# A change to a kernel

A Trainium2 kernel in raw Bass. Each change is traced through the code before it is run; then its result is given, and at the end why.

## The inputs

The reference program's inputs, by name, type and shape:

~~~text
L0_attn_x: float32 [2, 1024, 128]
L0_attn_W_in: float32 [128, 128]
L0_attn_W_k: float32 [256, 128]
L0_attn_W_v: float32 [256, 128]
L0_attn_W_q: float32 [256, 128]
L0_attn_W_beta: float32 [256, 128]
L0_attn_b_beta: float32 [8, 32]
L0_attn_W_out: float32 [128, 256]
L0_ffn_Wqkv: float32 [6, 128, 3072]
L0_ffn_q_scale: float32 [6, 64]
L0_ffn_k_scale: float32 [6, 64]
L0_ffn_Wo: float32 [6, 1024, 128]
L0_ffn_ln_g: float32 [6, 128]
L0_ffn_ln_b: float32 [6, 128]
L0_ffn_W1: float32 [6, 128, 682]
L0_ffn_b1: float32 [6, 682]
L0_ffn_W2: float32 [6, 341, 128]
L0_ffn_b2: float32 [6, 128]
~~~

## The kernel

This version passes the check below. Parts that the changes do not touch are left out, as marked.

~~~python
from contextlib import ExitStack
from functools import partial
import numpy as np
import concourse.bass as bass
from concourse import mybir
F32 = mybir.dt.float32
I32 = mybir.dt.int32
U32 = mybir.dt.uint32
ALU = mybir.AluOpType
ACT = mybir.ActivationFunctionType
AX_X = mybir.AxisListType.X
P = 128
DIM = 128
LAYERS = 6
HEADS, DH = 16, 64
WIN = 32
INNER = HEADS * DH
PAIRS = HEADS // 2
FF = int(DIM * 4 * 2 / 3)
RH, RN = 8, 32
RG = RH * RN // P
UNROLL, BLOCK = 8, 4
FF_CUTS = [(0, 128), (128, 256), (256, FF)]
LN_EPS = 1e-5
BANK = 512
RSQRT_MAGIC = float(0x5F3759DF)
ORDER = [("turnq", 0), ("turnk", 0), ("scorea", 0), ("scoreb", 0), ("turnq", 1), ("turnk", 1), ("mask", 0),
# ... lines 28 to 34 left out
AHEAD = ("load", "q", "k", "sumsq", "norm", "cosine", "rope", "v")
RING_USES = {"turnq": 2, "turnk": 2, "q": 2, "k": 2, "pturna": 2, "pturnb": 2, "v": 2}
def ring_offsets(order):
    at, out = 0, {}
    for name, b in order:
        if name in RING_USES:
            out[name, b] = at
            at += RING_USES[name]
    return out, at
FIRST = [s for s in ORDER if s[0] in AHEAD]
RING_AT, RING_N = ring_offsets(ORDER)
RING_AT0, RING_N0 = ring_offsets(FIRST)
ARENA = 23360
def build(nc, x, tables, mask, ident_in, spread_in, W_in, W_k, W_v, W_q, W_beta, b_beta, W_out,
          Wqkv, q_scale, k_scale, Wo, ln_g, ln_b, W1, b1, W2, b2, out, layers=LAYERS, phases=2):
    B, T, _ = x.shape
    POS = T // P
    SLOTS = POS * B
    ITERS = layers * POS
    A_N, B_N = 2 * (ITERS + 1), 2 * ITERS
    X_N = SLOTS + B_N
    X_BASE = [0, X_N + SLOTS]
    R_N = RING_N0 + RING_N * ITERS
    with ExitStack() as ctx:
        def sb(name, shape, dt=F32):
            return ctx.enter_context(nc.sbuf_tensor(name, shape, dt))
        def sem(name):
            return ctx.enter_context(nc.semaphore(name))
        arena = sb("arena", [P, ARENA])
        def carver(start=0):
            at = [start]
            def cut(shape):
                n = int(np.prod(shape[1:]))
                a, at[0] = at[0], at[0] + n
                assert at[0] <= ARENA, at[0]
                v = arena[0:shape[0], a:a + n]
                if len(shape) == 2:
                    return v
                names = "abcde"[:len(shape) - 1]
                return v.rearrange(f"p ({' '.join(names)}) -> p {' '.join(names)}",
                                   **dict(zip(names[1:], shape[2:])))
            cut.at = at
            return cut
# ... lines 78 to 125 left out
        GR = B * RG
# ... lines 127 to 131 left out
        prep, loop = carver(rec.at[0]), carver(rec.at[0])
        w_raw = prep([P, 11, P])
        xT = prep([P, SLOTS * P])
        xpT = prep([P, SLOTS * P])
        kq = prep([P, SLOTS // 2, 2, RH * RN])
        ksq = prep([P, SLOTS // 2, RH * RN])
        knorm = prep([P, SLOTS // 2 * RH])
        nt_r = prep([P, 3, SLOTS // 2 * RH])
        kq_in = loop([4, 2, 2, UNROLL * GR * RN])
        sq = loop([P, BLOCK + T, GR])
        keys = loop([P, UNROLL, GR, RN + 1])
        hist = loop([P, UNROLL, GR, RN + 1])
        prod = loop([P, B, RG, RN + 1])
        nd = loop([P, B, RG])
        upd = loop([P, B, RG, RN])
        decay = loop([P, B, RG, RN])
        arg = loop([P, B, RG, RN])
        qprod = loop([P, 2, GR, RN])
        gate = carver(rec.at[0])([P, T, GR])
        ring = [ctx.enter_context(nc.psum_tensor(f"ring{j}", [P, BANK], F32)) for j in range(2)]
        psS = ctx.enter_context(nc.psum_tensor("psS", [P, 2 * BANK], F32))
        psO = ctx.enter_context(nc.psum_tensor("psO", [P, 2 * BANK], F32))
        psM = [ctx.enter_context(nc.psum_tensor(f"psM{j}", [P, BANK], F32)) for j in range(2)]
        in_x = sem("in_x")
# ... lines 156 to 173 left out
        s_read = sem("s_read")
        sub_done = sem("sub_done")
        exp_done = sem("exp_done")
        p_ready = sem("p_ready")
# ... lines 178 to 189 left out
        gate_ready = sem("gate_ready")
# ... lines 191 to 201 left out
        kn_ready = sem("kn_ready")
        kq_stored = sem("kq_stored")
        in_kq = sem("in_kq")
        k_spread = sem("k_spread")
        q_spread = sem("q_spread")
        keys_ready = sem("keys_ready")
        q_used = sem("q_used")
        sq_ready = sem("sq_ready")
        state = sem("state")
        parts = [sem(f"parts{b}") for b in range(B)]
        arg_ready = sem("arg_ready")
        rdve = sem("rdve")
        gate_r = sem("gate_r")
# ... lines 215 to 218 left out
        W_DMAS = 14
        C_DMAS = 5
        CONSTS = 8
        LINKS = {"sumsq": 4, "norm": 1 + 12, "cosine": 1, "mask": 1, "prob": 2, "var": 1 + 12}
# ... lines 223 to 230 left out
        LN_LINKS = 3 + 12
        D_N = LN_LINKS + links_n0 + links_n * ITERS
        D_BASE = [0, D_N + LN_LINKS]
        def nA(ph, i1, b):
            return i1 * 2 + (A_N * ph + b)
        def nB(ph, i, b):
            return i * 2 + (B_N * ph + b)
        def ring_base(ph, i):
            return i * RING_N + (R_N * ph + RING_N0)
        def earlier(name, step):
            return sum(s[0] == name for s in ORDER[:ORDER.index(step)])
        def loads_of(ph, l):
            return l * (16 * W_DMAS) + 16 * W_DMAS * (layers * ph + 1)
        def slot_of(i, b):
            return (i % POS) * B + b
        def par(i):
            return (i // POS) % 2
        kq_dram = nc.dram_tensor("kq_dram", [2, 4, T, GR, RN], F32, kind="Internal").ap()
        R_ITERS = T // UNROLL
        HALVES = UNROLL // BLOCK
        BCOLS = BLOCK * GR * RN
        QCOLS = GR * RN
        N_PIECES = [3, SLOTS // 4, SLOTS // 4, RG * SLOTS // 4, RG * SLOTS // 4, SLOTS]
        PIECE = [sum(N_PIECES[:n]) for n in range(len(N_PIECES) + 1)]
        R_DMAS = 8
        STORES = SLOTS // 2 * 2 * RG
        def wait_apart(eng, *waits):
            values = [(sem_, v if isinstance(v, int) else eng.snap(v)) for sem_, v in waits]
            eng.wait_ge(consts, CONSTS)
            for sem_, v in values:
                eng.wait_ge(sem_, v)
        def ffn_over(eng):
            eng.wait_ge(fin, 1)
            eng.wait_ge(rot_ready, A_N)
            eng.wait_ge(v_rest, 16 * A_N)
            eng.wait_ge(chunk_out, R_N)
        START = 1
        early = {nc.tensor: (y_done, y2_done, ub_done), nc.scalar: (oT_ready, fs_ready, keys_ready),
                 nc.vector: (s_read, p_ready, gate_ready, arg_ready)}
        block = ctx.enter_context(nc.Block())
        @block.sync
        def _(sp):
            def load_layer(l, half):
                def put(dst, src):
                    sp.dma_start(dst, src).then_inc(in_w, 16)
# ... lines 276 to 288 left out
            def v_shift(ph, i1, b, rb, first=False):
                n = nA(ph, i1, b)
                if first and ph == 0:
                    sp.wait_ge(consts, CONSTS)
                else:
                    sp.wait_ge(pv_done, nB(ph, i1 - 1, b) + 1)
                sp.dma_start(v_sh[0:WIN, b, :], v_al[P - WIN:P, b, :]).then_inc(v_edge, 16)
                sp.wait_ge(chunk_out, rb + 2)
                sp.dma_start(v_sh[WIN:P, b, :], v_al[0:P - WIN, b, :]).then_inc(v_rest, 16)
# ... lines 298 to 306 left out
            def recurrence():
                ffn_over(sp)
                sp.dma_start(w_raw[:, 0, :], W_in).then_inc(in_r, 16)
                for j, w in enumerate((W_k, W_q, W_v, W_beta)):
                    sp.dma_start(w_raw[:, 1 + 2 * j:3 + 2 * j, :], w.rearrange("(g m) d -> m g d", g=RG)).then_inc(in_r, 16)
                sp.dma_start(w_raw[:, 9:11, :], W_out.rearrange("d (g m) -> d g m", g=RG)).then_inc(in_r, 16)
                with nc.allow_non_contiguous_dma("two columns"):
                    sp.dma_start(beta_bias, b_beta.rearrange("(g h) n -> (h n) g", g=RG)).then_inc(in_r, 16)
                sp.dma_start(spread, spread_in).then_inc(in_r, 16)
                for hf in range(2):
                    sp.wait_ge(kn_ready, hf + 1)
                    for n in range(SLOTS // 2):
                        slot = hf * (SLOTS // 2) + n
                        ps, b = slot // B, slot % B
                        for a in range(2):
                            for g in range(RG):
                                sp.dma_start(kq_dram[a, :, ps * P:(ps + 1) * P, b * RG + g, :].rearrange("h t j -> t h j"),
                                             kq[:, n, a, g * P:(g + 1) * P].rearrange("t (h j) -> t h j", j=RN)
                                             ).then_inc(kq_stored, 16)
                kq_rows = kq_dram.rearrange("a h t g j -> h a (t g j)")
                def load(it):
                    sp.dma_start(kq_in[:, bass.ds(it % 2, 1), :, :].rearrange("h r a n -> h (r a) n"),
                                 kq_rows[:, :, bass.ds((it % R_ITERS) * (UNROLL * GR * RN), UNROLL * GR * RN)]).then_inc(in_kq, 16)
                sp.wait_ge(kq_stored, 16 * 2 * STORES)
                load(0)
                with sp.Fori(0, R_ITERS) as it:
                    sp.wait_ge(q_spread, it * HALVES + 1)
                    sp.wait_ge(in_kq, it * 16 + 16)
                    load(it + 1)
            for ph in range(phases):
# ... lines 337 to 342 left out
                with sp.Fori(0, layers) as l:
                    sp.wait_ge(y2_done, l * (2 * POS) + B_N * ph + START)
                    load_layer((l + 1) % layers, (l + 1) % 2)
                    with sp.Fori(0, POS) as p:
# ... lines 347 to 355 left out
        def _(pool):
            def rope(ph, i1, b, rb, first=False):
                n = nA(ph, i1, b)
                if b == 0:
                    pool.wait_ge(in_w, loads_of(ph, i1 // POS))
                    if not first:
                        pool.wait_ge(rot_ready, nA(ph, i1 - 1, 0) + 1)
                    elif ph:
                        pool.wait_ge(rot_ready, nA(ph, 0, 0))
                        pool.wait_ge(rs_ready, nA(ph, 0, 0) * 4)
                    pool.tensor_tensor(rope_tab[:, bass.ds(i1 % 2, 1)], rope_base[:, bass.ds(i1 % POS, 1)],
                                       scales[:, bass.ds(par(i1), 1)], ALU.mult).then_inc(rt_ready, 1)
                    pool.wait_ge(rt_ready, i1 + (ITERS + 1) * ph + 1)
                wait_apart(pool, (qn_ready, n + 1), *([] if first and ph == 0 and b == 0 else [(rot_ready, n)]))
                h = DH // 2
                src = qk[:, b, :].rearrange("p (t h d) -> p t h d", t=2, d=DH)
                dst = rot[:, :].rearrange("p (t h d) -> p t h d", t=2, d=DH)
                for a, z in ((0, h), (h, DH)):
                    for t in range(2):
                        tab = rope_tab[:, bass.ds(i1 % 2, 1), 2 + t, a:z].broadcast_to([P, HEADS, h])
                        pool.tensor_tensor(dst[:, t, :, a:z], src[:, t, :, h - a:DH - a], tab,
                                           ALU.mult).then_inc(rs_ready, 1)
            pool.memset(ones[:, :], 1.0).then_inc(consts, 1)
            pool.memset(kT[:, :, :, :], 0.0).then_inc(consts, 1)
            pool.memset(v_al[:, :, :], 0.0).then_inc(consts, 1)
            pool.memset(p_pad[:, :, :], 0.0).then_inc(consts, 1)
            pool.memset(xs[:, :, P:P + 2], 0.0).then_inc(consts, 1)
            pool.memset(fs[:, :, P:P + 2], 0.0).then_inc(consts, 1)
            pool.memset(mean_col[:, :], 1.0 / DIM).then_inc(consts, 1)
            pool.wait_ge(in_const, 16 * C_DMAS)
            pool.tensor_scalar(center[:, :], ident[:, :], 1.0 / DIM, None, ALU.subtract).then_inc(consts, 1)
            def recurrence():
                ffn_over(pool)
                pool.wait_ge(kq_stored, 16 * 2 * STORES)
                pool.memset(hist[:, :, :, 0:RN], 0.0).then_inc(state, 1)
                pool.memset(hist[:, :, :, RN:RN + 1], 1.0).then_inc(state, 1)
                with pool.Fori(0, R_ITERS) as it:
                    for s in range(UNROLL):
                        for b in range(B):
                            at = s * 2 + b
                            g = slice(b * RG, (b + 1) * RG)
                            wait_apart(pool, (state, it * (2 * UNROLL) + (at + 1)))
                            bt = beta[:, bass.ds(it * UNROLL + s, 1), g].rearrange("p t g -> p (t g)")
                            pool.tensor_tensor(decay[:, b, :, :], hist[:, (s - 1) % UNROLL, g, 0:RN],
                                               bt.unsqueeze(2).broadcast_to([P, RG, RN]), ALU.mult).then_inc(parts[b], 1)
            for ph in range(phases):
                if ph:
                    recurrence()
                for step in FIRST:
                    if step[0] == "cosine":
                        rope(ph, 0, step[1], 0, first=True)
                with pool.Fori(0, layers) as l:
                    with pool.Fori(0, POS) as p:
                        i = l * POS + p
                        for step in ORDER:
                            if step[0] == "cosine":
                                rope(ph, i + 1, step[1], 0)
        @block.tensor
        def _(pe):
            def ring_chunk(u, rb, c, emit):
                if not isinstance(rb, int) or rb + c >= 2:
                    pe.wait_ge(chunk_out, rb + (c - 1))
                emit(ring[(u + c) % 2]).then_inc(ring_full, 1)
            def turn(ph, i, b, rb, u, first=False, part=0):
                pe.wait_ge(rot_ready, nA(ph, i, b) + 1)
                for c in range(2):
                    def emit(bank):
                        for j in range(4):
                            at = (8 * part + 4 * c + j) * P
                            ins = pe.transpose(bank[:, j * P:(j + 1) * P], qk[:, b, at:at + P], ident[:, :])
                        return ins
                    ring_chunk(u, rb, c, emit)
# ... lines 428 to 441 left out
            def load(ph, i1, b, rb, u, first=False):
                n = nA(ph, i1, b)
                pe.wait_ge(x_copied, n + 1)
                if first:
                    pe.wait_ge(x_done, X_BASE[ph] + SLOTS)
                else:
                    pe.wait_ge(x_done, i1 * 2 + (X_BASE[ph] + SLOTS - 4 + b + 1))
                pe.transpose(psM[b][:, 0:P], xcur[:, b, :], ident[:, :]).then_inc(x_turned, 1)
            def project(ph, i1, b, rb, u, chunks, col):
                pe.wait_ge(xs_ready, nA(ph, i1, b) + 1)
                pe.wait_ge(in_w, loads_of(ph, i1 // POS))
                for c in range(chunks):
                    at = col + c * BANK
                    ring_chunk(u, rb, c, lambda bank: pe.matmul(
                        bank[:, :], xs[:, b, 0:P], wqkv[:, bass.ds(par(i1), 1), at:at + BANK], start=True, stop=True))
            def q_proj(ph, i1, b, rb, u, first=False):
                project(ph, i1, b, rb, u, 2, 0)
            def k_proj(ph, i1, b, rb, u, first=False):
                project(ph, i1, b, rb, u, 2, INNER)
            def v_proj(ph, i1, b, rb, u, first=False):
                project(ph, i1, b, rb, u, 2, 2 * INNER)
            def pturn(ph, i, b, rb, u, first=False, part=0):
                pe.wait_ge(p_ready, nB(ph, i, b) + 1 + START)
                for c in range(2):
                    def emit(bank):
                        for j in range(4):
                            ins = pe.transpose(bank[:, j * P:(j + 1) * P], p_pad[:, 8 * part + 4 * c + j, :], ident[:, :])
                        return ins
                    ring_chunk(u, rb, c, emit)
            def psO_free(ph, i, step):
                pe.wait_ge(oT_ready, nB(ph, i, 0) + earlier("pvb", step) + START)
                pe.wait_ge(gate_ready, nB(ph, i, 0) + earlier("up", step) + START)
# ... lines 474 to 490 left out
            def out_proj(ph, i, b, rb, u, first=False):
                pe.wait_ge(oT_ready, nB(ph, i, b) + 1 + START)
                pe.wait_ge(xs_ready, nA(ph, i + 1, b) + 1)
                for k in range(PAIRS):
                    ins = pe.matmul(psM[b][:, 0:DIM], oT[:, k, :], wo[:, bass.ds(par(i), 1), k, :],
                                    start=(k == 0), stop=(k == PAIRS - 1))
                ins.then_inc(y_done, 1)
            def ln(ph, i, b, rb, u, first=False):
                pe.wait_ge(xmid_ready, nB(ph, i, b) + 1)
                pe.transpose(psM[b][:, 0:P], xmid[:, b, :], ident[:, :]).then_inc(m_turned, 1)
            def cent(ph, i, b, rb, u, first=False):
                pe.wait_ge(fs_ready, nB(ph, i, b) + 1 + START)
                pe.matmul(psM[b][:, 0:P], center[:, :], fs[:, b, 0:P], start=True, stop=True).then_inc(c_done, 1)
            def var(ph, i, b, rb, u, first=False):
                pe.wait_ge(c_ready, nB(ph, i, b) + 1)
                pe.matmul(psM[b][:, 0:1], csq[:, b, :], mean_col[:, :], start=True, stop=True).then_inc(var_done, 1)
            def up(ph, i, b, rb, u, first=False):
                psO_free(ph, i, ("up", b))
                for j in range(2):
                    ins = pe.matmul(psO[:, j * BANK:j * BANK + FF], cg[:, b, :],
                                    w1[:, bass.ds(par(i), 1), j * FF:(j + 1) * FF], start=True, stop=True)
                ins.then_inc(up_done, 1)
            def gturn(ph, i, b, rb, u, first=False):
                pe.wait_ge(g_ready, nB(ph, i, b) + 1)
                for j, (a, z) in enumerate(FF_CUTS):
                    ins = pe.transpose(psM[b][0:z - a, j * P:(j + 1) * P], ag[:, b, a:z], ident[:, :])
                ins.then_inc(g_turned, 1)
            def down(ph, i, b, rb, u, first=False):
                pe.wait_ge(gT_ready, nB(ph, i, b) + 1)
                for j, (a, z) in enumerate(FF_CUTS):
                    pe.matmul(psM[b][:, 0:DIM], gT[0:z - a, j, :], w2[0:z - a, bass.ds(par(i), 1), j, :],
                              start=(j == 0), stop=False)
                pe.matmul(psM[b][:, 0:DIM], ones[0:1, :], b2r[0:1, bass.ds(par(i), 1), :],
                          start=False, stop=True).then_inc(y2_done, 1)
# ... lines 525 to 528 left out
            def rb_of(ph, i, step):
                return ring_base(ph, i) + RING_AT[step]
            def recurrence():
                ffn_over(pe)
                pe.wait_ge(in_r, 16 * R_DMAS)
                def piece(u, emit):
                    if u >= 2:
                        pe.wait_ge(piece_out, u - 1)
                    emit(ring[u % 2]).then_inc(piece_full, 1)
                def turned(srcs):
                    def emit(bank):
                        for j, src in enumerate(srcs):
                            ins = pe.transpose(bank[:, j * P:(j + 1) * P], src, ident[:, :])
                        return ins
                    return emit
                for n in range(N_PIECES[0]):
                    piece(n, turned([w_raw[:, j, :] for j in range(4 * n, min(4 * n + 4, 11))]))
                pe.wait_ge(x_done, X_N + SLOTS)
                for n in range(N_PIECES[1]):
                    piece(PIECE[1] + n, turned([x_tok[:, j, :] for j in range(4 * n, 4 * n + 4)]))
                pe.wait_ge(piece_out, PIECE[2])
                for n in range(N_PIECES[2]):
                    piece(PIECE[2] + n, lambda bank: pe.matmul(
                        bank[:, :], w_t[:, 0, :], xT[:, n * BANK:(n + 1) * BANK], start=True, stop=True))
                pe.wait_ge(piece_out, PIECE[3])
                for j, first in ((3, 5), (4, 7)):
                    for n in range(N_PIECES[j]):
                        g, c = n // (SLOTS // 4), n % (SLOTS // 4)
                        piece(PIECE[j] + n, lambda bank: pe.matmul(
                            bank[:, :], w_t[:, first + g, :], xpT[:, c * BANK:(c + 1) * BANK], start=True, stop=True))
                for n in range(N_PIECES[5]):
                    piece(PIECE[5] + n, lambda bank: pe.matmul(
                        bank[:, :], xpT[:, n * P:(n + 1) * P], w_t[:, 1:5, :].rearrange("p w m -> p (w m)"),
                        start=True, stop=True))
                def spread_block(a, it, hb, bank):
                    return pe.matmul(bank[:, :], spread[:, :],
                                     kq_in[:, bass.ds(it % 2, 1), a, hb * BCOLS:(hb + 1) * BCOLS],
                                     start=True, stop=True)
                pe.wait_ge(in_kq, 16)
                pe.wait_ge(piece_out, PIECE[6])
                for nb in range(HALVES):
                    spread_block(0, 0, nb, ring[nb]).then_inc(k_spread, 1)
                spread_block(1, 0, 0, psM[1]).then_inc(q_spread, 1)
                spread_block(1, 0, 0, psM[0]).then_inc(q_spread, 1)
                with pe.Fori(0, R_ITERS) as it:
                    for hb in range(HALVES):
                        if hb == 0:
                            pe.wait_ge(in_kq, it * 16 + 32)
                        pe.wait_ge(keys_ready, it * HALVES + (hb + 1) + START)
                        spread_block(0, it + 1, hb, ring[hb]).then_inc(k_spread, 1)
                        nxt, nb = (it, 1) if hb == 0 else (it + 1, 0)
                        pe.wait_ge(q_used, (it * HALVES + (hb + 1)) * BLOCK)
                        spread_block(1, nxt, nb, psM[nb]).then_inc(q_spread, 1)
                pe.wait_ge(cell, 1)
                for slot in range(SLOTS):
                    ps, b = slot // B, slot % B
                    bank = (psS, psO)[slot // (SLOTS // 2)]
                    at = slot % (SLOTS // 2) * DIM
                    for g in range(RG):
                        ins = pe.matmul(bank[:, at:at + DIM], sq[:, BLOCK + ps * P:BLOCK + (ps + 1) * P, b * RG + g],
                                        w_t[:, 9 + g, :], start=(g == 0), stop=(g == RG - 1))
                ins.then_inc(cell_y, 1)
            for signal in early[nc.tensor]:
                pe.sem_inc(signal, START)
            pe.wait_ge(consts, CONSTS)
            for ph in range(phases):
# ... lines 595 to 600 left out
                with pe.Fori(0, layers) as l:
                    pe.wait_ge(bb_ready, l + (layers * ph + 1))
                    pe.wait_ge(in_w, loads_of(ph, l))
                    pe.wait_ge(oT_ready, l * (2 * POS) + B_N * ph + START)
                    pe.wait_ge(gate_ready, l * (2 * POS) + B_N * ph + START)
                    for j in range(2):
                        half = bass.ds(l % 2, 1)
# ... lines 608 to 619 left out
        def _(act):
            def copy(dst, src, scale=1.0):
                return act.activation(dst, src, ACT.Copy, scale=scale)
            def carry_in(dst, b, p_at, sem_):
                copy(dst[DIM // 2:DIM, b, 0:1],
                     dst[DIM // 2:DIM, b, bass.ds((P + 1) - (p_at + POS - 1) // POS, 1)]).then_inc(sem_, 1)
            def shift_in(dst, b, bank, sem_):
                half = DIM // 2
                copy(dst[0:half, b, 0:P], bank[0:half, 0:P])
                copy(dst[half:DIM, b, 1:P + 1], bank[half:DIM, 0:P]).then_inc(sem_, 1)
            def load(ph, i1, b, rb, first=False):
                n = nA(ph, i1, b)
                act.wait_ge(x_done, i1 * 2 + (X_BASE[ph] + b + 1))
                if not (first and ph == 0):
                    act.wait_ge(x_turned, n - 1)
                copy(xcur[:, b, :], x_tok[:, bass.ds(slot_of(i1, b), 1), :]).then_inc(x_copied, 1)
                if not (first and ph == 0):
                    act.wait_ge(xs_ready, n - 1)
# ... lines 638 to 641 left out
            def qk_out(ph, i1, b, rb, first=False, part=0):
                n = nA(ph, i1, b)
                if not (first and ph == 0):
                    act.wait_ge(rot_ready, n - 1)
                for c in range(2):
                    at, bank = part * INNER + c * BANK, ring[(rb[1] + c) % 2]
                    act.wait_ge(ring_full, rb[0] + (c + 1))
                    copy(qk[:, b, at:at + BANK], bank[:, :])
                    act.activation(scr[:, b, at:at + BANK], bank[:, :], ACT.Square).then_inc(chunk_out, 1)
            def v_out(ph, i1, b, rb, first=False):
                act.wait_ge(v_edge, (nA(ph, i1, b) + 1) * 16)
                for c in range(2):
                    act.wait_ge(ring_full, rb[0] + (c + 1))
                    copy(v_al[:, b, c * BANK:(c + 1) * BANK], ring[(rb[1] + c) % 2][:, :]).then_inc(chunk_out, 1)
            def turn(ph, i, b, rb, first=False, part=0):
                if part == 1:
                    copy(kT[:, b, :, 0:WIN],
                         kT[:, b, :, bass.ds((P + WIN) - ((i % POS + POS - 1) // POS) * WIN, WIN)]).then_inc(tail_copied, 1)
                    act.wait_ge(tail_copied, nB(ph, i, b) + 1)
                for c in range(2):
                    act.wait_ge(ring_full, rb[0] + (c + 1))
                    src = ring[(rb[1] + c) % 2][:, :].rearrange("p (j t) -> p j t", t=P)
                    dst = (kT if part else qT)[:, b, 4 * c:4 * c + 4, part * WIN:part * WIN + P]
                    copy(dst, src).then_inc(chunk_out, 1)
            def soft(ph, i, b, rb, first=False):
                act.wait_ge(sub_done, nB(ph, i, b) + 1)
                act.activation(sm[:, :, :], sm[:, :, :], ACT.Exp).then_inc(exp_done, 1)
            def pturn(ph, i, b, rb, first=False, part=0):
                for c in range(2):
                    act.wait_ge(ring_full, rb[0] + (c + 1))
                    src = ring[(rb[1] + c) % 2][:, :].rearrange("p (j t) -> p j t", t=P)
                    copy(pT[:, 8 * part + 4 * c:8 * part + 4 * c + 4, :], src).then_inc(chunk_out, 1)
            def pv(ph, i, b, rb, first=False):
                act.wait_ge(pv_done, nB(ph, i, b) + 1)
                act.wait_ge(y_done, nB(ph, i, b) + START)
                copy(oT[:, :, :], psO[:, :].rearrange("p (k t) -> p k t", t=P)).then_inc(oT_ready, 1)
            def ln(ph, i, b, rb, first=False):
                n = nB(ph, i, b)
                act.wait_ge(fs_ready, n + START)
                carry_in(fs, b, i % POS, fs_carry)
                act.wait_ge(m_turned, n + 1)
                act.wait_ge(fs_carry, n + 1)
                shift_in(fs, b, psM[b], fs_ready)
            def cent(ph, i, b, rb, first=False):
                act.wait_ge(c_done, nB(ph, i, b) + 1)
                act.activation(csq[:, b, :], psM[b][:, 0:P], ACT.Square)
                copy(cg[:, b, :], psM[b][:, 0:P], gcol[:, bass.ds(i // POS, 1)]).then_inc(c_ready, 1)
            def up(ph, i, b, rb, first=False):
                act.wait_ge(gate_ready, nB(ph, i, b) + 1 + START)
                act.activation(ag[:, b, FF:2 * FF], ag[:, b, FF:2 * FF], ACT.Gelu).then_inc(gelu_done, 1)
            def gturn(ph, i, b, rb, first=False):
                act.wait_ge(g_turned, nB(ph, i, b) + 1)
                act.wait_ge(y2_done, nB(ph, i, 0) + earlier("down", ("gturn", b)) + START)
                last = FF_CUTS[-1][1] - FF_CUTS[-1][0]
                copy(gT[:, 0:2, :], psM[b][:, 0:2 * P].rearrange("p (j t) -> p j t", t=P))
                copy(gT[0:last, 2, :], psM[b][0:last, 2 * P:3 * P]).then_inc(gT_ready, 1)
            steps = {"load": load, "q": qk_out, "k": partial(qk_out, part=1), "v": v_out, "turnq": turn,
                     "turnk": partial(turn, part=1), "mask": soft, "pturna": pturn, "pturnb": partial(pturn, part=1),
                     "pvb": pv,
                     "ln": ln, "cent": cent, "up": up, "gturn": gturn}
            def recurrence():
                ffn_over(act)
                def piece(u):
                    act.wait_ge(piece_full, u + 1)
                    return ring[u % 2]
                for n in range(N_PIECES[0]):
                    k = min(4, 11 - 4 * n)
                    copy(w_t[:, 4 * n:4 * n + k, :], piece(n)[:, 0:k * P].rearrange("p (w m) -> p w m", m=P)
                         ).then_inc(piece_out, 1)
                for n in range(N_PIECES[1]):
                    copy(xT[:, n * BANK:(n + 1) * BANK], piece(PIECE[1] + n)[:, :]).then_inc(piece_out, 1)
                for n in range(N_PIECES[2]):
                    act.activation(xpT[:, n * BANK:(n + 1) * BANK], piece(PIECE[2] + n)[:, :], ACT.Silu
                                   ).then_inc(piece_out, 1)
                for j, dst in ((3, v_neg), (4, beta)):
                    for n in range(N_PIECES[j]):
                        g, c = n // (SLOTS // 4), n % (SLOTS // 4)
                        bank = piece(PIECE[j] + n)[:, :].rearrange("p (s b t) -> p s b t", b=B, t=P)
                        d = dst[:, c * (BANK // B):(c + 1) * (BANK // B), g::RG].rearrange("p (s t) b -> p s b t", t=P)
                        if j == 3:
                            ins = copy(d, bank, -1.0)
                        else:
                            ins = act.activation(d, bank, ACT.Sigmoid, bias=beta_bias[:, g:g + 1])
                        ins.then_inc(piece_out, 1)
                for n in range(N_PIECES[5]):
                    if n == SLOTS // 2:
                        act.wait_ge(kq_stored, 16 * STORES)
                    copy(kq[:, n % (SLOTS // 2), :, :], piece(PIECE[5] + n)[:, :].rearrange("p (a m) -> p a m", a=2)
                         ).then_inc(piece_out, 1)
                def keys_out(n_of, it, hb, first=False):
                    act.wait_ge(k_spread, n_of + 1)
                    if not first:
                        act.wait_ge(arg_ready, (n_of - 1) * (2 * BLOCK) + START)
                    ks = slice(hb * BLOCK, (hb + 1) * BLOCK)
                    copy(keys[:, ks, :, 0:RN].rearrange("p t g j -> p (t g) j"), ring[hb][:, :].rearrange("p (n j) -> p n j", j=RN))
                    copy(keys[:, ks, :, RN],
                         v_neg[:, bass.ds(it * UNROLL + hb * BLOCK, BLOCK), :]).then_inc(keys_ready, 1)
                act.wait_ge(state, 2)
                keys_out(0, 0, 0, first=True)
                with act.Fori(0, R_ITERS) as it:
                    for hb in range(HALVES):
                        for s in range(hb * BLOCK, (hb + 1) * BLOCK):
                            for b in range(B):
                                act.wait_ge(arg_ready, it * (2 * UNROLL) + (2 * s + b + 1) + START)
                                act.activation(hist[:, s, b * RG:(b + 1) * RG, 0:RN], arg[:, b, :, :], ACT.Tanh
                                               ).then_inc(state, 1)
                            if s == hb * BLOCK:
                                if hb == 0:
                                    keys_out(it * HALVES + 1, it, 1)
                                else:
                                    keys_out(it * HALVES + 2, (it + 1) % R_ITERS, 0)
                act.wait_ge(sq_ready, T + BLOCK)
                act.wait_ge(q_spread, R_ITERS * HALVES + 2)
                act.wait_ge(in_kq, 16 * (R_ITERS + 1))
                act.activation(gate, sq[:, BLOCK:, :], ACT.Sigmoid).then_inc(gate_r, 1)
            for signal in early[nc.scalar]:
                act.sem_inc(signal, START)
            act.wait_ge(consts, CONSTS)
            for ph in range(phases):
                if ph:
                    recurrence()
# ... lines 763 to 766 left out
                with act.Fori(0, layers) as l:
                    act.wait_ge(ub_done, l + layers * ph + START)
                    act.activation(bbc[:, :], ones[:, :], ACT.Copy, scale=bcol[:, bass.ds(l, 1)]).then_inc(bb_ready, 1)
                    act.wait_ge(ub_done, l + (layers * ph + 1) + START)
                    act.wait_ge(gate_ready, l * (2 * POS) + B_N * ph + START)
                    copy(up_bias[:, :].rearrange("p (j f) -> p j f", j=2),
                         psO[:, :].rearrange("p (j f) -> p j f", j=2)[:, :, 0:FF]).then_inc(ub_ready, 1)
# ... lines 774 to 781 left out
        def _(dv):
            chain = [0, 0]
            chain_sem = [dve]
            def link(ins):
                chain[1] += 1
                ins.then_inc(chain_sem[0], 1)
                dv.wait_ge(chain_sem[0], chain[0] + chain[1])
# ... lines 789 to 798 left out
            def sumsq(ph, i1, b, rb, first=False):
                for c in range(4):
                    dv.wait_ge(chunk_out, rb[c // 2] + (c % 2 + 1))
                    ins = dv.tensor_reduce(ss[:, b, 8 * c:8 * c + 8],
                                           scr[:, b, c * BANK:(c + 1) * BANK].rearrange("p (h d) -> p h d", d=DH),
                                           AX_X, ALU.add)
                    link(ins)
            def norm(ph, i1, b, rb, first=False):
                link(dv.tensor_scalar(ss[:, b, :], ss[:, b, :], 1e-24, None, ALU.max))
                rsqrt(ss[:, b, :], ss[:, b, :], 2 * HEADS)
                q = qk[:, b, :].rearrange("p (h d) -> p h d", d=DH)
                dv.tensor_tensor(q, q, ss[:, b, :].unsqueeze(2).broadcast_to([P, 2 * HEADS, DH]),
                                 ALU.mult).then_inc(qn_ready, 1)
# ... lines 812 to 821 left out
            def rope(ph, i1, b, rb, first=False):
                n = nA(ph, i1, b)
                dv.wait_ge(rs_ready, (n + 1) * 4)
                dv.tensor_tensor(qk[:, b, :], scr[:, b, :], rot[:, :], ALU.add).then_inc(rot_ready, 1)
# ... lines 826 to 853 left out
            def out_proj(ph, i, b, rb, first=False):
                dv.wait_ge(y_done, nB(ph, i, b) + 1 + START)
                dv.tensor_tensor(xmid[:, b, :], psM[b][:, 0:DIM], x_tok[:, bass.ds(slot_of(i, b), 1), :].squeeze(1),
                                 ALU.add).then_inc(xmid_ready, 1)
            def var(ph, i, b, rb, first=False):
                dv.wait_ge(var_done, nB(ph, i, b) + 1)
                link(dv.tensor_scalar(rstd[:, b:b + 1], psM[b][:, 0:1], LN_EPS, None, ALU.add))
                rsqrt(rstd[:, b:b + 1], rstd[:, b:b + 1], 1)
            def up(ph, i, b, rb, first=False):
                n = nB(ph, i, b)
                dv.wait_ge(up_done, n + 1)
                for j in range(2):
                    ins = dv.scalar_tensor_tensor(out=ag[:, b, j * FF:(j + 1) * FF], in0=psO[:, j * BANK:j * BANK + FF],
                                                  scalar=rstd[:, b:b + 1], in1=up_bias[:, j * FF:(j + 1) * FF],
                                                  op0=ALU.mult, op1=ALU.add)
                ins.then_inc(gate_ready, 1)
            def gate_mul(ph, i, b, rb, first=False):
                dv.wait_ge(gelu_done, nB(ph, i, b) + 1)
                dv.tensor_tensor(ag[:, b, 0:FF], ag[:, b, 0:FF], ag[:, b, FF:2 * FF], ALU.mult).then_inc(g_ready, 1)
            def down(ph, i, b, rb, first=False):
                dv.wait_ge(y2_done, nB(ph, i, b) + 1 + START)
                dv.tensor_tensor(x_tok[:, bass.ds(slot_of(i, b), 1), :].squeeze(1), psM[b][:, 0:DIM], xmid[:, b, :],
                                 ALU.add).then_inc(x_done, 1)
            steps = {"sumsq": sumsq, "norm": norm, "cosine": cosine, "rope": rope, "mask": mask_, "prob": prob,
                     "wo": out_proj, "var": var, "up": up, "gate": gate_mul, "down": down}
            def run(step, ph, i, rb, base, first=False):
                chain[0], chain[1] = base, 0
                steps[step[0]](ph, i, step[1], rb, first)
                assert chain[1] == LINKS.get(step[0], 0), (step, chain[1])
            def layernorm(ph, base):
# ... lines 884 to 892 left out
                for s in range(SLOTS):
                    dv.tensor_scalar(x_tok[:, s, :], x_in[:, s, :], mv[:, s, 0:1], rs16[:, s:s + 1],
                                     ALU.subtract, ALU.mult).then_inc(x_done, 1)
            def recurrence():
                ffn_over(dv)
# ... lines 898 to 910 left out
                        kn = k[:, n, :].rearrange("p (h j) -> p h j", j=RN)
                        ins = dv.tensor_tensor(kn, kn, knorm[:, n * RH:(n + 1) * RH].unsqueeze(2).broadcast_to([P, RH, RN]),
                                               ALU.mult)
                    ins.then_inc(kn_ready, 1)
                base = chain[1]
                dv.wait_ge(kq_stored, 16 * 2 * STORES)
                def query(n_of, hb, k):
                    if k == 0:
                        dv.wait_ge(q_spread, n_of + 1)
                    dv.tensor_tensor(qprod[:, k % 2, :, :], hist[:, (1 - hb) * BLOCK + k, :, 0:RN],
                                     psM[1 - hb][:, k * QCOLS:(k + 1) * QCOLS].rearrange("p (g j) -> p g j", j=RN),
                                     ALU.mult).then_inc(q_used, 1)
                def query_sum(n_of, k):
                    dv.wait_ge(q_used, n_of * BLOCK + (k + 1))
                    dv.tensor_reduce(sq[:, bass.ds(n_of * BLOCK + k, 1), :].rearrange("p t g -> p (t g)"),
                                     qprod[:, k % 2, :, :], AX_X, ALU.add).then_inc(sq_ready, 1)
                of_seq = [slice(b * RG, (b + 1) * RG) for b in range(B)]
                def product(b, s, state_at):
                    dv.wait_ge(state, state_at)
                    dv.tensor_tensor(prod[:, b, :, :], hist[:, (s - 1) % UNROLL, of_seq[b], :],
                                     keys[:, s % UNROLL, of_seq[b], :], ALU.mult).then_inc(rdve, 1)
                def product_sum(b, at):
                    dv.wait_ge(rdve, at)
                    dv.tensor_reduce(nd[:, b, :], prod[:, b, :, :], AX_X, ALU.add).then_inc(rdve, 1)
                def update(b, s, at):
                    dv.wait_ge(rdve, at)
                    dv.tensor_tensor(upd[:, b, :, :], keys[:, s, of_seq[b], 0:RN],
                                     nd[:, b, :].unsqueeze(2).broadcast_to([P, RG, RN]), ALU.mult).then_inc(parts[b], 1)
                def argument(b, at):
                    dv.wait_ge(parts[b], at)
                    dv.tensor_tensor(arg[:, b, :, :], decay[:, b, :, :], upd[:, b, :, :],
                                     ALU.subtract).then_inc(arg_ready, 1)
                dv.wait_ge(keys_ready, 1 + START)
                product(0, 0, 1)
                product_sum(0, base + 1)
                base += 2
                per = 4
                with dv.Fori(0, R_ITERS) as it:
                    for s in range(UNROLL):
                        hb, k, at = s // BLOCK, s % BLOCK, it * (per * UNROLL) + (base + per * s)
                        n_of, t = it * HALVES + hb, it * UNROLL + s
                        update(0, s, at)
                        query(n_of, hb, k)
                        argument(0, (it * UNROLL + (s + 1)) * 2)
                        product(1, s, it * (2 * UNROLL) + (2 * s + 2))
                        query_sum(n_of, k)
                        product_sum(1, at + 1)
                        if k == BLOCK - 1:
                            dv.wait_ge(keys_ready, it * HALVES + (hb + 2) + START)
                        product(0, s + 1, it * (2 * UNROLL) + (2 * s + 3))
                        update(1, s, at + 2)
                        product_sum(0, at + 3)
                        argument(1, (it * UNROLL + (s + 1)) * 2)
                dv.wait_ge(state, 2 * T + 2)
                for k in range(BLOCK):
                    query(R_ITERS * HALVES, 0, k)
                    query_sum(R_ITERS * HALVES, k)
                dv.wait_ge(sq_ready, T + BLOCK)
                chain[0], chain[1] = base + per * T, 0
                g1, s1 = gate.rearrange("p t g -> p (t g)"), sq[:, BLOCK:, :].rearrange("p t g -> p (t g)")
                dv.wait_ge(gate_r, 1)
                link(dv.tensor_tensor(g1, g1, s1, ALU.mult))
                dv.tensor_tensor(s1, g1, s1, ALU.mult).then_inc(cell, 1)
                dv.wait_ge(cell_y, 1)
                for n, bank in enumerate((psS, psO)):
                    xi = x_in[:, n * (SLOTS // 2):(n + 1) * (SLOTS // 2), :].rearrange("p s d -> p (s d)")
# ... lines 977 to 983 left out
            for ph in range(phases):
# ... lines 985 to 1001 left out
                dv.scalar_tensor_tensor(out=x_in[:, :, :].rearrange("p s d -> p (s d)"),
                                        in0=x_tok[:, :, :].rearrange("p s d -> p (s d)"), scalar=0.5,
                                        in1=x_in[:, :, :].rearrange("p s d -> p (s d)"),
                                        op0=ALU.mult, op1=ALU.add).then_inc(fin, 1)
                dv.wait_ge(fin, 2 * ph + 1)
def rope_tables(n):
# ... lines 1008 to 1021 left out
def window_masks():
    q = np.arange(P)
    c = np.arange(2 * WIN)[None, :]
    far = (c > (q % WIN)[:, None] + WIN) | (c < (q % WIN)[:, None])
    edge = far | ((q < WIN)[:, None] & (c < WIN))
    return (np.stack([edge, far], 1) * -np.finfo(np.float32).max).astype(np.float32)
def spread_matrix():
    return np.repeat(np.eye(P // RN, dtype=np.float32), RN, axis=1)
def kernel(**inputs):
# ... lines 1031 to 1042 left out
    aps = {n.removeprefix("attn_").removeprefix("ffn_"):
           nc.dram_tensor(f"in_{n}", a.shape, mybir.dt.from_np(a.dtype), kind="ExternalInput").ap()
           for n, a in arrays.items()}
    out = nc.dram_tensor("out_x", shape, F32, kind="ExternalOutput").ap()
# ... lines 1047 to 1050 left out
~~~

## The check

Each version is built for the chip and then run in the instruction-level simulator with its race detector on. The run must end, and the outputs must be finite and agree with the reference within bounds. A version can fail by a data race, a semaphore race, a deadlock, NaN or inf, wrong values, a read of memory that it has not written, or a refusal by the build. The simulator fills memory that was never written with NaN and refuses most reads of bytes that still belong to an earlier tile.

## Change 1, to the kernel above

~~~diff
--- before.py
+++ after.py
@@ -138,7 +138,8 @@
         knorm = prep([P, SLOTS // 2 * RH])
         nt_r = prep([P, 3, SLOTS // 2 * RH])
         kq_in = loop([4, 2, 2, UNROLL * GR * RN])
-        sq = loop([P, BLOCK + T, GR])
+        SQ_0 = BLOCK + 1
+        sq = loop([P, SQ_0 + T, GR])
         keys = loop([P, UNROLL, GR, RN + 1])
         hist = loop([P, UNROLL, GR, RN + 1])
         prod = loop([P, B, RG, RN + 1])
@@ -146,6 +147,7 @@
         upd = loop([P, B, RG, RN])
         decay = loop([P, B, RG, RN])
         arg = loop([P, B, RG, RN])
+        queries = loop([P, 2, GR, RN])
         qprod = loop([P, 2, GR, RN])
         gate = carver(rec.at[0])([P, T, GR])
         ring = [ctx.enter_context(nc.psum_tensor(f"ring{j}", [P, BANK], F32)) for j in range(2)]
@@ -205,7 +207,8 @@
         k_spread = sem("k_spread")
         q_spread = sem("q_spread")
         keys_ready = sem("keys_ready")
-        q_used = sem("q_used")
+        q_copied = sem("q_copied")
+        qp_ready = sem("qp_ready")
         sq_ready = sem("sq_ready")
         state = sem("state")
         parts = [sem(f"parts{b}") for b in range(B)]
@@ -266,7 +269,8 @@
             eng.wait_ge(chunk_out, R_N)
         START = 1
         early = {nc.tensor: (y_done, y2_done, ub_done), nc.scalar: (oT_ready, fs_ready, keys_ready),
-                 nc.vector: (s_read, p_ready, gate_ready, arg_ready)}
+                 nc.vector: (s_read, p_ready, gate_ready, arg_ready),
+                 nc.gpsimd: (qp_ready,)}
         block = ctx.enter_context(nc.Block())
         @block.sync
         def _(sp):
@@ -375,6 +379,8 @@
                         tab = rope_tab[:, bass.ds(i1 % 2, 1), 2 + t, a:z].broadcast_to([P, HEADS, h])
                         pool.tensor_tensor(dst[:, t, :, a:z], src[:, t, :, h - a:DH - a], tab,
                                            ALU.mult).then_inc(rs_ready, 1)
+            for signal in early[nc.gpsimd]:
+                pool.sem_inc(signal, START)
             pool.memset(ones[:, :], 1.0).then_inc(consts, 1)
             pool.memset(kT[:, :, :, :], 0.0).then_inc(consts, 1)
             pool.memset(v_al[:, :, :], 0.0).then_inc(consts, 1)
@@ -389,15 +395,25 @@
                 pool.wait_ge(kq_stored, 16 * 2 * STORES)
                 pool.memset(hist[:, :, :, 0:RN], 0.0).then_inc(state, 1)
                 pool.memset(hist[:, :, :, RN:RN + 1], 1.0).then_inc(state, 1)
+                pool.memset(qprod[:, 1, :, :], 0.0).then_inc(state, 1)
+                def query(t, s):
+                    pool.tensor_tensor(qprod[:, s % 2, :, :], hist[:, (s + BLOCK) % UNROLL, :, 0:RN], queries[:, s % 2, :, :],
+                                       ALU.mult).then_inc(qp_ready, 1)
                 with pool.Fori(0, R_ITERS) as it:
                     for s in range(UNROLL):
                         for b in range(B):
                             at = s * 2 + b
                             g = slice(b * RG, (b + 1) * RG)
-                            wait_apart(pool, (state, it * (2 * UNROLL) + (at + 1)))
+                            wait_apart(pool, (state, it * (2 * UNROLL) + (at + 2)))
                             bt = beta[:, bass.ds(it * UNROLL + s, 1), g].rearrange("p t g -> p (t g)")
                             pool.tensor_tensor(decay[:, b, :, :], hist[:, (s - 1) % UNROLL, g, 0:RN],
                                                bt.unsqueeze(2).broadcast_to([P, RG, RN]), ALU.mult).then_inc(parts[b], 1)
+                        wait_apart(pool, (q_copied, it * UNROLL + (s + 1)))
+                        query(it * UNROLL + s, s)
+                for s in range(BLOCK):
+                    pool.wait_ge(q_copied, T + s + 1)
+                    pool.wait_ge(sq_ready, T + s)
+                    query(T + s, s)
             for ph in range(phases):
                 if ph:
                     recurrence()
@@ -577,7 +593,7 @@
                         pe.wait_ge(keys_ready, it * HALVES + (hb + 1) + START)
                         spread_block(0, it + 1, hb, ring[hb]).then_inc(k_spread, 1)
                         nxt, nb = (it, 1) if hb == 0 else (it + 1, 0)
-                        pe.wait_ge(q_used, (it * HALVES + (hb + 1)) * BLOCK)
+                        pe.wait_ge(q_copied, (it * HALVES + (hb + 1)) * BLOCK)
                         spread_block(1, nxt, nb, psM[nb]).then_inc(q_spread, 1)
                 pe.wait_ge(cell, 1)
                 for slot in range(SLOTS):
@@ -585,7 +601,7 @@
                     bank = (psS, psO)[slot // (SLOTS // 2)]
                     at = slot % (SLOTS // 2) * DIM
                     for g in range(RG):
-                        ins = pe.matmul(bank[:, at:at + DIM], sq[:, BLOCK + ps * P:BLOCK + (ps + 1) * P, b * RG + g],
+                        ins = pe.matmul(bank[:, at:at + DIM], sq[:, SQ_0 + ps * P:SQ_0 + (ps + 1) * P, b * RG + g],
                                         w_t[:, 9 + g, :], start=(g == 0), stop=(g == RG - 1))
                 ins.then_inc(cell_y, 1)
             for signal in early[nc.tensor]:
@@ -736,11 +752,17 @@
                     copy(keys[:, ks, :, 0:RN].rearrange("p t g j -> p (t g) j"), ring[hb][:, :].rearrange("p (n j) -> p n j", j=RN))
                     copy(keys[:, ks, :, RN],
                          v_neg[:, bass.ds(it * UNROLL + hb * BLOCK, BLOCK), :]).then_inc(keys_ready, 1)
-                act.wait_ge(state, 2)
+                def queries_out(n_of, hb, k):
+                    if k == 0:
+                        act.wait_ge(q_spread, n_of + 1)
+                    copy(queries[:, k % 2, :, :].rearrange("p g j -> p (g j)"),
+                         psM[1 - hb][:, k * QCOLS:(k + 1) * QCOLS]).then_inc(q_copied, 1)
+                act.wait_ge(state, 3)
                 keys_out(0, 0, 0, first=True)
                 with act.Fori(0, R_ITERS) as it:
                     for hb in range(HALVES):
                         for s in range(hb * BLOCK, (hb + 1) * BLOCK):
+                            queries_out(it * HALVES + hb, hb, s - hb * BLOCK)
                             for b in range(B):
                                 act.wait_ge(arg_ready, it * (2 * UNROLL) + (2 * s + b + 1) + START)
                                 act.activation(hist[:, s, b * RG:(b + 1) * RG, 0:RN], arg[:, b, :, :], ACT.Tanh
@@ -750,10 +772,14 @@
                                     keys_out(it * HALVES + 1, it, 1)
                                 else:
                                     keys_out(it * HALVES + 2, (it + 1) % R_ITERS, 0)
-                act.wait_ge(sq_ready, T + BLOCK)
+                for k in range(BLOCK):
+                    if k >= 2:
+                        act.wait_ge(qp_ready, T + k - 1 + START)
+                    queries_out(R_ITERS * HALVES, 0, k)
+                act.wait_ge(sq_ready, T + SQ_0)
                 act.wait_ge(q_spread, R_ITERS * HALVES + 2)
                 act.wait_ge(in_kq, 16 * (R_ITERS + 1))
-                act.activation(gate, sq[:, BLOCK:, :], ACT.Sigmoid).then_inc(gate_r, 1)
+                act.activation(gate, sq[:, SQ_0:, :], ACT.Sigmoid).then_inc(gate_r, 1)
             for signal in early[nc.scalar]:
                 act.sem_inc(signal, START)
             act.wait_ge(consts, CONSTS)
@@ -914,16 +940,10 @@
                     ins.then_inc(kn_ready, 1)
                 base = chain[1]
                 dv.wait_ge(kq_stored, 16 * 2 * STORES)
-                def query(n_of, hb, k):
-                    if k == 0:
-                        dv.wait_ge(q_spread, n_of + 1)
-                    dv.tensor_tensor(qprod[:, k % 2, :, :], hist[:, (1 - hb) * BLOCK + k, :, 0:RN],
-                                     psM[1 - hb][:, k * QCOLS:(k + 1) * QCOLS].rearrange("p (g j) -> p g j", j=RN),
-                                     ALU.mult).then_inc(q_used, 1)
-                def query_sum(n_of, k):
-                    dv.wait_ge(q_used, n_of * BLOCK + (k + 1))
-                    dv.tensor_reduce(sq[:, bass.ds(n_of * BLOCK + k, 1), :].rearrange("p t g -> p (t g)"),
-                                     qprod[:, k % 2, :, :], AX_X, ALU.add).then_inc(sq_ready, 1)
+                def query_sum(t, s):
+                    dv.wait_ge(qp_ready, t + START)
+                    dv.tensor_reduce(sq[:, bass.ds(t, 1), :].rearrange("p t g -> p (t g)"), qprod[:, (s - 1) % 2, :, :],
+                                     AX_X, ALU.add).then_inc(sq_ready, 1)
                 of_seq = [slice(b * RG, (b + 1) * RG) for b in range(B)]
                 def product(b, s, state_at):
                     dv.wait_ge(state, state_at)
@@ -941,33 +961,31 @@
                     dv.tensor_tensor(arg[:, b, :, :], decay[:, b, :, :], upd[:, b, :, :],
                                      ALU.subtract).then_inc(arg_ready, 1)
                 dv.wait_ge(keys_ready, 1 + START)
-                product(0, 0, 1)
+                product(0, 0, 2)
                 product_sum(0, base + 1)
                 base += 2
                 per = 4
                 with dv.Fori(0, R_ITERS) as it:
                     for s in range(UNROLL):
                         hb, k, at = s // BLOCK, s % BLOCK, it * (per * UNROLL) + (base + per * s)
-                        n_of, t = it * HALVES + hb, it * UNROLL + s
+                        t = it * UNROLL + s
                         update(0, s, at)
-                        query(n_of, hb, k)
-                        argument(0, (it * UNROLL + (s + 1)) * 2)
-                        product(1, s, it * (2 * UNROLL) + (2 * s + 2))
-                        query_sum(n_of, k)
+                        argument(0, (t + 1) * 2)
+                        product(1, s, it * (2 * UNROLL) + (2 * s + 3))
+                        query_sum(t, s)
                         product_sum(1, at + 1)
                         if k == BLOCK - 1:
                             dv.wait_ge(keys_ready, it * HALVES + (hb + 2) + START)
-                        product(0, s + 1, it * (2 * UNROLL) + (2 * s + 3))
+                        product(0, s + 1, it * (2 * UNROLL) + (2 * s + 4))
                         update(1, s, at + 2)
                         product_sum(0, at + 3)
-                        argument(1, (it * UNROLL + (s + 1)) * 2)
-                dv.wait_ge(state, 2 * T + 2)
-                for k in range(BLOCK):
-                    query(R_ITERS * HALVES, 0, k)
-                    query_sum(R_ITERS * HALVES, k)
-                dv.wait_ge(sq_ready, T + BLOCK)
+                        argument(1, (t + 1) * 2)
+                dv.wait_ge(state, 2 * T + 3)
+                for s in range(SQ_0):
+                    query_sum(T + s, s)
+                dv.wait_ge(sq_ready, T + SQ_0)
                 chain[0], chain[1] = base + per * T, 0
-                g1, s1 = gate.rearrange("p t g -> p (t g)"), sq[:, BLOCK:, :].rearrange("p t g -> p (t g)")
+                g1, s1 = gate.rearrange("p t g -> p (t g)"), sq[:, SQ_0:, :].rearrange("p t g -> p (t g)")
                 dv.wait_ge(gate_r, 1)
                 link(dv.tensor_tensor(g1, g1, s1, ALU.mult))
                 dv.tensor_tensor(s1, g1, s1, ALU.mult).then_inc(cell, 1)
~~~

### Trace

1. Hunks in order.
- `sq` is [P, 5+T, GR]; `queries` [P,2,GR,RN] is new, so `qprod` shifts.
- Semaphore `q_used` goes; `q_copied` and `qp_ready` come, with `qp_ready` in `early` for gpsimd.
- Pool gives `qp_ready` its START, zeroes `qprod[:,1]` (third `state` count), moves its `state` waits up by one, and runs `query(t)` each step plus four in a tail.
- PE waits on `q_copied` before refilling `psM`, and reads `sq` from SQ_0.
- ScalarE copies `psM` to `queries[:, k%2]` each step, waits `state` 3, has a tail of four copies with a `qp_ready` wait for k>=2, and gates from SQ_0.
- VectorE loses the multiply, sums the previous step's product, moves its `state` waits, and has a tail of five sums.

2. Arena. B=2 follows from `at = s * 2 + b`, so GR=4. `psS` and `psO` each hold SLOTS/2*128 <= 1024 columns; take the largest case, SLOTS=16 and T=1024. Prep takes 1408+2048+2048+4096+2048+64+192 = 11904. The loop carve was 4096+4112+1056+1056+132+4+384+256 = 11096 and becomes 11356. Prep remains the larger, so the peak does not grow. `gate` ends at 4096, where `sq` begins, so those do not overlap.

3. Do `queries` (10844..11100) and `qprod` (11100..11356) land on live prep data? They lie on `ksq`, 9600..11648. Its printed context is partly left out in `recurrence`, but normalization precedes `kn_ready`, then the stores, and Pool's memset follows `pool.wait_ge(kq_stored, 16 * 2 * STORES)`. ScalarE's first copy follows `act.wait_ge(state, 3)`. Placement closes on those waits.

4. Operand legality. Pool reads `hist` and `queries`, both SBUF, and writes `qprod` in SBUF. The Trainium skill (PSUM page) bars GpSimd from PSUM; the ScalarE copy takes the data out of `psM` first. That rule is met.

5. `state` values. Pool memsets give 1, 2, 3; tanh (t,b) gives 3+2t+b+1. Decay (1,0) waits at+2 = 4, tanh (0,0). Decay (T-1,1) waits 2T+1, tanh (T-2,1). `product(1,1)` waits 5, tanh (0,1); `product(0,1)` waits 4. `product(0,0,2)` also comes after `keys_ready`, which ScalarE raises after state 3. These agree.

6. Is `qprod[:,1]` written before `query_sum(0)`? That sum waits only `qp_ready` 1, met by START alone. `product(1, 0, 3)` stands before it on VectorE and waits `state` 3, the third memset. Closed.

7. Index meaning. Query t reads hist slot (s+4)%8, time t-4. `query_sum(t)` reads slot (s-1)%2, query t-1, into `sq[t]`. Therefore `sq[5+τ]` is time τ. The tail writes sq[T..T+4], the last of T+5 rows. `psM[1-hb]` column k matches the old multiply. Values are right.

8. `qprod` overwrite. Query t overwrites query t-2, read by `query_sum(t-1)`. Before query t Pool has waited 2t+3, tanh (t-1,1), which needs argument (1,t-1), issued behind that sum on VectorE's FIFO with several operations between. In the tail `pool.wait_ge(sq_ready, T + s)` names query_sum(T+s-1) exactly. Good.

9. `hist`. Middle trip t=12: query 12 reads slot 0, time 8, covered by `state`. Tanh 16 overwrites slot 0 after argument (0,16); that needs decay (0,16), behind query 12 on every Pool core, and VectorE has also passed `qp_ready` waits for later queries. In the tail, query T+3 reads slot 7: `sq_ready` T+3 implies VectorE passed state 2T+3. Closed.

10. PE refill of `psM`. Copies 0..3 read `psM[1]`; PE waits `q_copied` 4, then writes `psM[1]`. Copies 4..7 read `psM[0]`, and PE waits 8. At the last half PE waits T. The tail reads `psM[1]` after `q_spread` 2*R_ITERS+1, produced at the last trip's hb=0. No same-bank overlap.

11. Cycles. In the loop, copy t needs only `q_spread` and ScalarE's earlier work. Query t needs copy t; sum t needs query t-1; argument (0,t) needs decay (0,t), behind query t-1. The third `q_spread` needs `q_copied` 4 and keys 0. No cycle.

12. `queries` overwrite in the loop. Copy t writes slot t%2, last read by query t-2. ScalarE has waited for argument (1,t-1), `arg_ready` 2t+START. VectorE issued that after `query_sum(t-1)`, whose `qp_ready` wait is t-1+START, meaning query t-2 is complete. Each copy in the loop is ordered, for t=2, t=12 and T-1 alike.

13. `queries` overwrite in ScalarE's tail. For k=0, slot 0 was last read by query T-2; step 12's argument with `arg_ready` 2T+START covers it. For k=2, `qp_ready >= T+1+START` means T+1 queries, through query T. For k=3, it means through query T+1. Both right.

14. What protects k=1? It writes `queries[:,1]`, last read by query T-1, because T-1 is odd. The guard is `if k >= 2`, so k=1 waits for nothing; `if k == 0` leaves out `q_spread` too. The needed count would be T queries plus START.

15. Could an earlier wait imply query T-1? The last `arg_ready` needs VectorE's `query_sum(T-1)`, which waits only for query T-2, and decay (1,T-1), which Pool issues before query T-1. `q_spread` 2R+1 at k=0 needs PE to have seen `q_copied` T-4. The last `keys_ready` is ScalarE's own. The first thing that waits for query T-1 is VectorE's tail `query_sum(T)`, and ScalarE does not wait on it before k=1. Thus Pool's read of `queries[:,1]` and ScalarE's write to it are unordered. Separate engines synchronize only by semaphores.

16. Timing usually favours the read: query T-1 can begin after decay (1,T-1), while ScalarE still has the last tanh and copy k=0 to run. That is no ordering, and a detector of unordered accesses should report it.

17. Semaphores themselves: `qp_ready` is raised by Pool only, `q_copied` by ScalarE only, `state` by Pool until ScalarE's wait at 3. No unordered mixed increments appear on these three.

18. Weighing: indices, counts, capacity and progress hold. The one fault is the tail copy k=1 over `queries[:,1]`, unordered with Pool's query T-1 on every schedule. The forecast is a data race report; the values themselves would probably come out right.

Verdict before the run: it fails with a data race (chance of passing: 7 in 100).

### Result

The version failed with a data race.

~~~text
RaceCondition: Single-core race (core 0)
WRITE(arena) without proper synchronization with prior op READ(arena) which is Pool instruction #3529, but this WRITE is only synchronized with Pool instructions through #3528.
Prior Instruction I-956 :  PL TensorTensor wait:S[q_copied]>=R[Pool_tmp_953] out=[dt.float32@arena_set+20958:[[23360, 128], [1, 128]]] in=[dt.float32@arena_set+19394:[[23360, 128], [33, 4], [1, 32]], dt.float32@arena_set+20702:[[23360, 128], [1, 128]]] op=AluOpType.mult  update:S[qp_ready]++1
Current Instruction I-3368 : ACT Activation out=[dt.float32@arena_set+20702:[[23360, 128], [1, 128]]] in=[dt.float32@psM1_set+128:[[512, 128], [1, 128]], 0, 1, 0] func=ActivationFunctionType.Copy  update:S[q_copied]++1
~~~

## Trying a fix

Steps 14 and 15 found it. The WRITE at `arena_set+20702`, fed from `psM1_set+128`, is tail copy k=1 into `queries[:,1]`; Pool instruction #3529 is query T-1, reading those columns, while ScalarE is synchronized only through #3528. The guard `if k >= 2` must admit k=1.

~~~diff
--- before.py
+++ after.py
@@ -774,5 +774,5 @@
                                     keys_out(it * HALVES + 2, (it + 1) % R_ITERS, 0)
                 for k in range(BLOCK):
-                    if k >= 2:
+                    if k >= 1:
                         act.wait_ge(qp_ready, T + k - 1 + START)
                     queries_out(R_ITERS * HALVES, 0, k)
~~~

For k=1 the existing formula gives T+START, reached when query T-1 completes. That query needs only copies already issued, so the new wait adds no cycle. Its count may be passed by query T, but that increment follows the counted ones on Pool. Copy k=0 remains covered by the last `arg_ready`, and k=2 and k=3 keep their waits. The remaining risk is another unordered pair hidden behind this report; none was found in the tail. Chance of passing: 92 in 100.

The patched version passed the check.

The run confirms that the added wait orders copy k=1 behind query T-1 for the checker; the patched version was not run on a chip. The patch cures the fault and gives up only the overlap of those two instructions. No other place needs mending in the printed tail. In the forecast, "needs only copies already issued" is too narrow: Pool reaches query T-1 after decay (1,T-1), which also waits for earlier tanh results.

## Why change 1 failed

The deciding rule comes from the Trainium skill's architecture page: engines run independently and only a semaphore orders them.

Before the change there was no `queries` buffer to reuse. VectorE multiplied straight out of `psM`, in the loop and in the tail, and PE refilled a bank only after `q_used`.

A chip has the same hazard. If the copy won, the product for time T-5 would use the query of time T-3; not run.

The trace in hindsight. The forecast of a data race was right. Steps 14 and 15 decided it, and they hold: the unguarded k=1 copy, the needed count of T queries plus START, and the finding that the last `arg_ready` reaches decay (1,T-1) but not query T-1.

The recount gives 11356 words for the new loop carve, 2T+3 for the last tanh, T-4 for the copies PE had seen, and T+1 and T+2 queries behind the waits at k=2 and k=3.

The pass of the patched version settles, for the checker, the in-loop reuse in steps 8, 9 and 12. Step 3 rested partly on left-out lines of `recurrence`. Step 18's "would probably come out right" was a guess that no run shows.

To carry over. When one engine writes a two-slot buffer that another engine reads, and the loop is followed by a tail, check each of the first two tail writes against the last read of its own slot. The loop's final wait may cover only one of them, because it can stop one consumer instruction short.
